# A change to a kernel

A Trainium2 kernel in raw Bass. Each change is traced through the code before it is run; then its result is given, and at the end why.

## The inputs

From the reference program:

~~~python
kernel_name = 'mk_adaln_d1_jaxref_r2_8c51b6'
~~~

The reference program's inputs, by name, type and shape:

~~~text
L0_attn_x: float32 [1, 8192, 512]
L0_attn_A: float32 [512, 16, 16]
L0_attn_Bm: float32 [512, 16]
L0_attn_Cm: float32 [512, 16]
L0_attn_Dm: float32 [512]
L0_attn_ln_w: float32 [512]
L0_attn_ln_b: float32 [512]
L0_attn_W_out: float32 [512, 512]
L0_attn_b_out: float32 [512]
L0_ffn_Win: float32 [512, 64]
L0_ffn_bin_: float32 [64]
L0_ffn_W1: float32 [64, 16]
L0_ffn_b1: float32 [64, 16]
L0_ffn_W2: float32 [64, 16]
L0_ffn_b2: float32 [64]
L0_ffn_Wout: float32 [64, 512]
L0_ffn_bout: float32 [512]
L0_c: float32 [1, 512]
L0_wmod: float32 [512, 3072]
~~~

## The kernel

This version passes the check below. Parts that the changes do not touch are left out, as marked.

~~~python
import numpy as np
import concourse.bass as bass
from concourse import mybir
from contextlib import ExitStack
P = 128
D = 512
T = 8192
NS = 16
L = P
NC = T // L
GC = P // NS
NG = D // GC
HALVES = 2
HG = NG // HALVES
HD = D // HALVES
OCT = HG // 8
LEVELS = 7
PW = L
H0 = L - NC
SCANS = 6
STEPS = LEVELS * OCT
SSTEPS = SCANS * OCT
HSTEPS = STEPS + SSTEPS
QB = D // P
M = 64
INNER = 16
EPS = 1e-5
TPS = 4
NT = NC // TPS
TPU = 2
NU = NC // TPU
UW = TPU * P
XS = 8
FP = 2
LAG = 4
RELU_RING = 4
XR = 14
XC = 6
CB = 8
NB = NC // CB
MOD_STEP = 8
LNB = 4
LNA = 8
BDR = 4
BW = 4 * NS
QD = range(0, P, BW)
def adaln_ssm_kernel(nc, x_in, A_in, Bm_in, Cm_in, Dm_in, lnw_in, lnb_in, Wo_in, bo_in,
                     Win_in, bin_in, W1_in, b1_in, W2_in, b2_in, Wout_in, bout_in, c_in, wmod_in, out):
    f32 = mybir.dt.float32
    bf16 = mybir.dt.bfloat16
    ALU = mybir.AluOpType
    ACT = mybir.ActivationFunctionType
    AX = mybir.AxisListType
    kscr = nc.dram_tensor("kernel_taps", [D, 2 * L], f32, kind="Internal").ap()
    x_t = x_in[0].rearrange("(c p) d -> p c d", p=P)
    out_t = out[0].rearrange("(c p) d -> p c d", p=P)
    ctx = ExitStack()
    with ctx:
        def sb(name, shape, dt=f32):
            return ctx.enter_context(nc.sbuf_tensor(name, shape, dt))
        def sem(name):
            return ctx.enter_context(nc.semaphore(name))
        XY = sb("XY", [P, NB, D // 2, CB, 2])
        def column(c):
            return XY[:, c // CB, :, c % CB, :]
        def rows_of(ap):
            return ap.rearrange("p (i a) -> p i a", a=2)
        def pair_of(i):
            return XY[:, :, i, :, :].rearrange("p b c a -> p b (c a)")
        def channel(d):
            return XY[:, :, d // 2, :, d % 2]
        def flat_block(b):
            return XY[:, b, :, :, :].rearrange("p i c a -> p (i c a)")
        A0 = sb("arenaA", [P, 8736])
        PV = A0[:, 0:HG * 144].rearrange("p (g w) -> p g w", w=144)
        WP = A0[:, 4608:4608 + HG * 129].rearrange("p (g w) -> p g w", w=129)
        C0 = sb("arenaC", [P, 8192])
        BDs = C0[:, 0:2048].rearrange("p (r g m) -> p r g m", r=BDR, g=8)
        BDTs = C0[:, 2048:4096].rearrange("p (r g m) -> p r g m", r=BDR, g=8)
        UR = C0[:, 4096:5120]
        ROWS = sb("ROWS", [P, 4, D])
        ident = sb("ident", [P, P])
        bcs = sb("bcs", [P, 256])
        mask8 = sb("mask8", [P, GC])
        par = sb("par", [P, 2])
        par4 = sb("par4", [P, 4])
        ST = sb("ST", [P, 3, NC])
        ccol = sb("ccol", [P, QB])
        DmT = sb("DmT", [P, QB])
        cbsb = sb("cbsb", [P, 2 * QB])
        lnwb = sb("lnwb", [P, 2 * QB])
        bs6 = sb("bs6", [P, 4, 6])
        half_neg = sb("half_neg", [P, 8])
        CA1, SA, GA, GB = (ROWS[:, i, :] for i in range(4))
        mean_x, rstd_x, nmr_x = (ST[:, i, :] for i in range(3))
        wm = [flat_block(4 + i // 2)[:, (i % 2) * 2048:(i % 2 + 1) * 2048].rearrange("p (k n) -> p k n", k=QB) for i in range(6)]
        crep = GB.rearrange("p (k m) -> p k m", k=4)
        bcn = bcs[:, 0:128]
        CST = bcs[:, 0:128]
        BCT = bcs[:, 128:256]
        CM = UR.rearrange("p (g c) -> p g c", c=4 * GC)
        Uring = C0[:, 5120:6144].rearrange("p (r w) -> p r w", r=2)
        ktz = C0[:, 6144:6656].rearrange("p (b w) -> p b w", b=2)
        BDH = UR.rearrange("p (r h c) -> p r h c", r=2, h=GC)
        Tring = C0[:, 5120:8192].rearrange("p (r h i) -> p r h i", r=3, h=GC)
        xst = [C0[:, 5120 + r * D:5120 + (r + 1) * D] for r in range(XC)]
        xst += [flat_block(NB - 1)[:, r * D:(r + 1) * D] for r in range(XR - XC)]
        def slot(c):
            return c % XR if c < NC - 2 else c - (NC - 2)
        def turn(c):
            return 16 * (c // XR + 1) if c < NC - 2 else 16 * ((NC - 3) // XR + 2)
        ktu = C0[:, 6656:6912].rearrange("p (b w) -> p b w", b=2)
        ktsa = C0[:, 6912:7168].rearrange("p (b w) -> p b w", b=2)
        kts = C0[:, 7168:7424]
        zT = A0[:, 0:2048].rearrange("p (r q t) -> p r q t", r=2, q=QB)
        x2T = A0[:, 2048:3072].rearrange("p (q t) -> p q t", q=QB)
        hatX = A0[:, 3072:4096].rearrange("p (t d) -> p t d", t=TPU)
        rr = A0[:, 4096:5120].rearrange("p (r t) -> p r t", r=RELU_RING)
        gS = GA.rearrange("p (r t) -> p r t", r=2)
        hatY = C0[:, 0:1024].rearrange("p (t d) -> p t d", t=TPU)
        xr = [C0[:, 1024 * i:1024 * (i + 1)].rearrange("p (t d) -> p t d", t=TPU) for i in (1, 4, 5, 6, 7)]
        xr += [A0[:, 1024 * i:1024 * (i + 1)].rearrange("p (t d) -> p t d", t=TPU) for i in range(5, 8)]
        WoN = C0[:, 0:2048].rearrange("p (o d) -> p o d", o=QB)
        WoT = C0[:, 2048:4096].rearrange("p (q d) -> p q d", q=QB)
        Grow = CA1
        tmp = SA
        b1row, b2row = C0[:, 0:512], C0[:, 512:1024]
        part = C0[:, 1024:1280].bitcast(bf16)
        WoutN = C0[:, 1280:1792]
        WoutS = GB
        WinS = sb("WinS", [P, QB, M])
# ... lines 132 to 136 left out
        SB = b1f[:, 128:192]
# ... lines 138 to 149 left out
        PS = ctx.enter_context(nc.psum_tensor("PS", [P, 8, 512], f32))
        def pv_ps(r):
            return PS[:, 2 * r:2 * r + 2, :].rearrange("p b (s w) -> p (b s) w", w=128)
        def w_ps(r):
            return PS[:, 4 + r, :].rearrange("p (g w) -> p g w", w=64)
        S = {}
        for name in ("consts", "ident_r", "ld_c", "ld_bc", "ld_A", "ld_small", "silu_r", "crep_r", "mod_mm", "mod_ev",
                     "bct_mm", "bct_ev", "par_r", "v0_r", "w0_r",
                     "bn_r", "rst_r", "xh_r", "dchain", "pchain", "em_r", "pick_r", "cst_mm", "cst_ev", "parca_r", "suf_r",
                     "ksa_r", "ktt_mm", "ktt_ev", "yb_mm", "yb_ev", "sv_r",
                     "bdp_r", "bdt_r", "lvl_mm", "lvl_ev", "scan_h", "cm_r", "kz_r", "k_mm", "w128_mm", "w128_ev", "kt_r", "k_saved",
                     "ut_mm", "ut_ev", "u_mm", "u_ev", "bdh_r", "o_mm", "t_mm", "y_ev", "bz_r",
                     "ld_wo", "wo_tr", "wo_ev", "ld_w", "prep_r", "prep_mm",
                     "ty_mm", "gelu_r", "o1_mm", "x2_r", "yst", "yr_r", "yh_r", "x2st", "x2rs", "xh2_r", "tx_mm", "xT_r",
# ... lines 164 to 167 left out
        t_ld = [sem(f"t_ld{r}") for r in range(3)]
        xc_ld = [sem(f"xc_ld{r}") for r in range(XS)]
        x_st = [sem(f"x_st{r}") for r in range(XS)]
        MOD_ORDER = [1, 0, 4, 3, 2, 5]
        H_A, H_B = range(INNER // 2), range(INNER // 2, INNER)
        def tiles_of(n):
            return range(NC * n // STEPS, NC * (n + 1) // STEPS)
        block = ctx.enter_context(nc.Block())
        @block.sync
        def _(sp):
            with nc.allow_non_contiguous_dma(reason="columns of a few hundred elements"):
                sp.dma_start(ccol[:, :], c_in[0].rearrange("(k p) -> p k", p=P)).then_inc(S["ld_c"], 16)
                sp.dma_start(bcn[0:64, :], Bm_in.rearrange("(g c) n -> g (c n)", c=GC)).then_inc(S["ld_bc"], 16)
                sp.dma_start(bcn[64:128, :], Cm_in.rearrange("(g c) n -> g (c n)", c=GC)).then_inc(S["ld_bc"], 16)
                wv = wmod_in.rearrange("(k p) n -> p k n", p=P)
            Av = A_in.rearrange("(g c) n m -> (c n) g m", c=GC)
            def load_A(half):
                sp.dma_start(PV[:, :, PW:PW + NS], Av[:, half * HG:(half + 1) * HG, :]).then_inc(S["ld_A"], 16)
            load_A(0)
            with nc.allow_non_contiguous_dma(reason="columns of a few hundred elements"):
                sp.dma_start(DmT[:, :], Dm_in.rearrange("(k p) -> p k", p=P)).then_inc(S["ld_small"], 16)
                sp.dma_start(lnwb[:, 0:QB], lnw_in.rearrange("(k p) -> p k", p=P)).then_inc(S["ld_small"], 16)
                sp.dma_start(lnwb[:, QB:], lnb_in.rearrange("(k p) -> p k", p=P)).then_inc(S["ld_small"], 16)
            def load_x(c):
                if c >= XR:
                    sp.wait_ge(S["xh_r"], (c - XR if c < NC - 2 else NC - 8 + slot(c)) + 1)
                sp.dma_start(xst[slot(c)], x_t[:, c, :]).then_inc(x_ld[slot(c)], 16)
            for c in range(NC):
                load_x(c)
                if c >= XR - 1 and (c - XR + 1) % 3 == 0 and (c - XR + 1) // 3 < 6:
# ... lines 198 to 200 left out
            def load_last_weights(g):
                with nc.allow_non_contiguous_dma(reason="columns of a few hundred elements"):
                    if g == 1:
                        sp.wait_ge(S["lvl_mm"], HALVES * HSTEPS)
                        sp.dma_start(WoN, Wo_in.rearrange("(o p) d -> p o d", p=P)).then_inc(S["ld_wo"], 16)
                    if g == 4:
                        sp.dma_start(WinS[:, :, :], Win_in.rearrange("(q p) m -> p q m", p=P)).then_inc(S["ld_w"], 16)
                    if g in (5, 6):
                        rows = slice(64 * (g - 5), 64 * (g - 4))
                        for dst, src in ((W1c, W1_in), (b1c, b1_in), (W2c, W2_in)):
                            sp.dma_start(dst[rows, :], src).then_inc(S["ld_w"], 16)
                    if g in (7, 8):
                        rows = slice(64 * (g - 7), 64 * (g - 6))
                        sp.dma_start(b2c[rows, :], b2_in.rearrange("(m a) -> m a", a=1)).then_inc(S["ld_w"], 16)
                        sp.dma_start(binc[rows, :], bin_in.rearrange("(m a) -> m a", a=1)).then_inc(S["ld_w"], 16)
                    if g == 11:
                        sp.wait_ge(S["wo_tr"], QB)
                        sp.dma_start(b1row, bo_in.partition_broadcast(P)).then_inc(S["ld_w"], 16)
                        sp.dma_start(b2row, bout_in.partition_broadcast(P)).then_inc(S["ld_w"], 16)
                    if g in (12, 13):
                        sp.dma_start(WoutN[64 * (g - 12):64 * (g - 11), :], Wout_in).then_inc(S["ld_w"], 16)
            for half in range(HALVES):
                if half:
                    sp.wait_ge(S["o_mm"], half * HG)
                    sp.wait_ge(S["bdh_r"], half * HG)
                    load_A(half)
                sp.wait_ge(S["kt_r"], 2 * (half + 1))
                sp.dma_start(kscr[half * HD:(half + 1) * HD, :].rearrange("(b p) w -> p b w", p=P), ktz).then_inc(S["k_saved"], 16)
                sp.wait_ge(S["k_saved"], 16 * (half + 1))
                sp.wait_ge(S["u_mm"], 8 * (half + 1))
                sp.wait_ge(S["yb_mm"], half + 1)
                for g in range(HG):
                    n = half * HG + g
                    if n >= 3:
                        sp.wait_ge(S["t_mm"], n - 2)
                    row = (half * HG + g) * GC
                    src = bass.AP(kscr.tensor, row * 2 * L, [[1, P], [2 * L, GC], [1, L]])
                    sp.dma_start(Tring[:, n % 3, :, :], src).then_inc(t_ld[n % 3], 16)
                    if half == HALVES - 1:
                        load_last_weights(g)
            sp.wait_ge(S["t_mm"], NG)
            sp.wait_ge(S["bdh_r"], NG)
            def load_unit(u):
                sp.dma_start(xr[u % XS], x_t[:, u * TPU:(u + 1) * TPU, :]).then_inc(xc_ld[u % XS], 16)
            for u in range(XS):
                if u == 0:
                    sp.wait_ge(S["prep_r"], 2)
                load_unit(u)
            for u in range(NU):
                b = u % XS
                sp.wait_ge(S["x3_r"], TPU * (u + 1))
                sp.dma_start(out_t[:, u * TPU:(u + 1) * TPU, :], xr[b]).then_inc(x_st[b], 16)
                if u + XS < NU:
                    sp.wait_ge(x_st[b], 16 * (u // XS + 1))
                    load_unit(u + XS)
            for b in range(XS):
                sp.wait_ge(x_st[b], 16 * ((NU - 1 - b) // XS + 1))
        @block.gpsimd
        def _(gp):
            nch = [0]
            def chain(ins):
                nch[0] += 1
                ins.then_inc(S["pchain"], 1)
                gp.wait_ge(S["pchain"], nch[0])
# ... lines 265 to 268 left out
            gp.memset(ones_bf[:, :], 1.0).then_inc(S["consts"], 1)
            chain(gp.memset(mask8[:, :], 1.0))
            chain(gp.affine_select(out=mask8[:, :], in_=mask8[:, :], compare_op=ALU.is_ge, fill=0.0, base=0,
                                   pattern=[[-NS, GC]], channel_multiplier=1))
            gp.affine_select(out=mask8[:, :], in_=mask8[:, :], compare_op=ALU.is_ge, fill=0.0, base=NS - 1,
                             pattern=[[NS, GC]], channel_multiplier=-1).then_inc(S["consts"], 1)
            gp.wait_ge(S["consts"], 3)
            def rstd_of(var, mean, rstd, nmr, w, done):
                chain(gp.tensor_scalar(rstd, var, EPS, 0.0, ALU.add, ALU.add))
                chain(gp.tensor_tensor(rstd, rstd, half_neg[:, 0:w], ALU.pow))
                chain(gp.tensor_tensor(nmr, mean, rstd, ALU.mult))
                gp.tensor_scalar(nmr, nmr, -1.0, 0.0, ALU.mult, ALU.add).then_inc(done, 1)
            def power_blocks(half, n):
                step = half * HSTEPS + n
# ... lines 283 to 286 left out
                if step >= BDR:
                    gp.wait_ge(S["lvl_mm"], step - BDR + 1)
                    gp.wait_ge(S["bdt_r"], step - BDR + 1)
                src = PV[:, 8 * (n % OCT):8 * (n % OCT) + 8, PW:PW + NS].unsqueeze(2).to_broadcast([P, 8, 4, NS])
                msk = par4[:, :].unsqueeze(1).unsqueeze(3).to_broadcast([P, 8, 4, NS])
                gp.tensor_tensor(BDs[:, step % BDR, :, :].rearrange("p g (a m) -> p g a m", m=NS), src, msk,
                                 ALU.mult).then_inc(S["bdp_r"], 1)
            gp.wait_ge(S["par_r"], 6)
            for half in range(HALVES):
                base = half * HSTEPS
                for n in range(STEPS):
                    power_blocks(half, n)
                    if half == 0:
                        for c in tiles_of(n):
                            c1 = 0 if c == 0 else c + 2
                            if c1 % LNB == 0 and c1 < NC:
                                gp.wait_ge(S["bn_r"], c1 + LNB)
                                cc = slice(c1, c1 + LNB)
                                rstd_of(rstd_x[:, cc], mean_x[:, cc], rstd_x[:, cc], nmr_x[:, cc], LNB, S["rst_r"])
                    if half == 0 and n == STEPS - 4:
                        gp.wait_ge(S["cst_mm"], 1)
                        chain(gp.memset(suffix, 1.0))
                        gp.affine_select(out=suffix, in_=suffix, compare_op=ALU.is_ge, fill=0.0, base=0,
                                         pattern=[[-1, P]], channel_multiplier=1).then_inc(S["suf_r"], 1)
                    if n == STEPS - 2:
                        if half == 0:
                            gp.wait_ge(S["bct_ev"], 1)
                        else:
                            gp.wait_ge(S["o_mm"], half * HG)
                        chain(gp.memset(CM, 0.0))
                        for m in range(4):
                            cb = BCT[:, 64 + half * HG + m:64 + (half + 1) * HG:4].unsqueeze(2).to_broadcast([P, HG // 4, GC])
                            gp.tensor_tensor(CM[:, m::4, GC * m:GC * m + GC], cb,
                                             mask8[:, :].unsqueeze(1).to_broadcast([P, HG // 4, GC]), ALU.mult).then_inc(S["cm_r"], 1)
                if half == 0:
                    gp.wait_ge(S["xh_r"], NC)
                else:
                    gp.wait_ge(S["t_mm"], half * HG)
                gp.memset(ktz, 0.0).then_inc(S["kz_r"], 1)
                for i in range(OCT):
                    power_blocks(half, STEPS + i)
                gp.wait_ge(S["k_mm"], half + 1)
                gp.memset(BDH[:, :, :, 0:1], 0.0).then_inc(S["bz_r"], 1)
                for i in range(OCT, SSTEPS):
                    power_blocks(half, STEPS + i)
                for g in range(HG):
                    n = half * HG + g
                    if g % 8 == 0:
                        gp.wait_ge(S["scan_h"], half * SSTEPS + SSTEPS - OCT + g // 8 + 1)
                    if g >= 2:
                        gp.wait_ge(S["o_mm"], n - 1)
                    gp.tensor_tensor(BDH[:, g % 2, :, 1:NC], PV[:, g, H0:H0 + NC - 1].unsqueeze(1).to_broadcast([P, GC, NC - 1]),
                                     mask8[:, :].unsqueeze(2).to_broadcast([P, GC, NC - 1]), ALU.mult).then_inc(S["bdh_r"], 1)
            def rstd_y(v):
                gp.wait_ge(S["yst"], v + 1)
                if v >= 2:
                    gp.wait_ge(S["yh_r"], TPS * (v - 1))
                rstd_of(mvy[:, :, 1], mvy[:, :, 0], sy[:, v % 2, 0, :], sy[:, v % 2, 1, :], TPS, S["yr_r"])
            def residual(u):
                gp.wait_ge(xc_ld[u % XS], 16 * (u // XS + 1))
                for t in range(TPU):
                    c = TPU * u + t
                    chain(gp.tensor_scalar(tmp, xr[u % XS][:, t, :], rstd_x[:, c:c + 1], nmr_x[:, c:c + 1], ALU.mult, ALU.add))
                    chain(gp.tensor_tensor(tmp, tmp, Grow, ALU.mult))
                    gp.tensor_tensor(xr[u % XS][:, t, :], xr[u % XS][:, t, :], tmp, ALU.add).then_inc(S["xres_r"], 1)
                    gp.wait_ge(S["xres_r"], c + 1)
            gp.wait_ge(S["prep_r"], 2)
            rstd_y(0)
            residual(0)
            rstd_y(1)
            residual(1)
            for u in range(NU):
                gp.wait_ge(S["x2st"], u + 1)
                if u >= 2:
# ... lines 361 to 364 left out
                    rstd_y(u // 2 + 2)
                if u + 2 < NU:
                    residual(u + 2)
        @block.scalar
        def _(act):
            act.wait_ge(S["ld_c"], 16)
            act.activation(ccol[:, :], ccol[:, :], ACT.Silu).then_inc(S["silu_r"], 1)
            act.wait_ge(S["bct_mm"], 1)
            act.activation(BCT, PS[:, 7, 0:128], ACT.Copy).then_inc(S["bct_ev"], 1)
            act.wait_ge(S["bct_ev"], 1)
            def normalise_x(c):
                act.wait_ge(S["rst_r"], c // LNB + 1)
                if c % CB == 0 and 4 <= c // CB < 7:
                    act.wait_ge(S["mod_mm"], 2 * (c // CB - 3))
                if c == NC - CB:
                    act.wait_ge(S["xh_r"], NC - CB)
                act.activation(column(c), rows_of(xst[slot(c)]), ACT.Identity, scale=rstd_x[:, c:c + 1],
                               bias=nmr_x[:, c:c + 1]).then_inc(S["xh_r"], 1)
            for half in range(HALVES):
                base = half * HSTEPS
                if half:
                    act.wait_ge(S["o_mm"], half * HG)
                    act.wait_ge(S["bdh_r"], half * HG)
                act.activation(PV[:, :, PW - 1], BCT[:, half * HG:(half + 1) * HG], ACT.Copy).then_inc(S["v0_r"], 1)
                act.activation(WP[:, :, L], BCT[:, 64 + half * HG:64 + (half + 1) * HG], ACT.Copy).then_inc(S["v0_r"], 1)
                for c in tiles_of(0) if half == 0 else ():
                    normalise_x(c)
                for n in range(STEPS):
                    if half == 0 and n + 1 < STEPS:
                        for c in tiles_of(n + 1):
                            normalise_x(c)
                    k, o, r, w = n // OCT, n % OCT, (base + n) % 2, 2 ** (n // OCT)
                    if half == 0 and n == STEPS - 4:
                        act.wait_ge(S["cst_mm"], 1)
                        act.activation(CST, PS[:, 6, 0:128], ACT.Copy).then_inc(S["cst_ev"], 1)
                    act.wait_ge(S["lvl_mm"], base + n + 1)
                    act.activation(PV[:, 8 * o:8 * o + 8, PW:PW + NS], pv_ps(r)[:, :, w:w + NS], ACT.Copy)
                    act.activation(PV[:, 8 * o:8 * o + 8, PW - 2 * w:PW - w], pv_ps(r)[:, :, 0:w], ACT.Copy)
                    act.activation(WP[:, 8 * o:8 * o + 8, L + 1 - 2 * w:L + 1 - w], w_ps(r)[:, :, 0:w], ACT.Copy).then_inc(S["lvl_ev"], 1)
                act.wait_ge(S["w128_mm"], half + 1)
                act.activation(WP[:, :, 0], PS[:, 5, 0:HG], ACT.Copy).then_inc(S["w128_ev"], 1)
                for q in range(8):
                    n = 8 * half + q
# ... lines 408 to 413 left out
                    if q == 5:
                        act.wait_ge(S["ktt_mm"], half + 1)
                        act.activation(kts, PS[:, 4, HD:2 * HD], ACT.Copy).then_inc(S["ktt_ev"], 1)
                act.wait_ge(S["yb_mm"], half + 1)
                act.wait_ge(S["sv_r"], half + 1)
                act.activation(PV[:, :, 0:GC], PS[:, 5, HD:2 * HD].rearrange("p (g h) -> p g h", h=GC), ACT.Copy).then_inc(S["yb_ev"], 1)
                for i in range(SSTEPS):
                    k, o, n = i // OCT, i % OCT, base + STEPS + i
                    r = n % 2
                    act.wait_ge(S["lvl_mm"], n + 1)
                    act.activation(PV[:, 8 * o:8 * o + 8, PW:PW + NS], pv_ps(r)[:, :, NC:NC + NS], ACT.Copy).then_inc(S["lvl_ev"], 1)
            def yhat(u):
                v = u * TPU // TPS
                act.wait_ge(S["yr_r"], v + 1)
                if u >= 1:
                    act.wait_ge(S["ty_mm"], 2 * u)
                for t in range(TPU):
                    i = (u * TPU + t) % TPS
                    act.activation(rows_of(hatY[:, t, :]), column(u * TPU + t), ACT.Identity, scale=sy[:, v % 2, 0, i:i + 1],
                                   bias=sy[:, v % 2, 1, i:i + 1]).then_inc(S["yh_r"], 1)
            def gelu(u):
                if u >= 2:
                    act.wait_ge(S["o1_mm"], TPU * (u - 1))
                for q in range(QB):
                    act.wait_ge(S["ty_mm"], 2 * u + q // 2 + 1)
                    act.activation(zT[:, u % 2, q, :].rearrange("p (t i) -> p t i", i=P),
                                   PS[:, q // 2, (q % 2) * UW:(q % 2 + 1) * UW].rearrange("p (t i) -> p t i", i=P)[:, :, ::-1],
                                   ACT.Gelu, scale=lnwb[:, q:q + 1], bias=lnwb[:, QB + q:QB + q + 1]).then_inc(S["gelu_r"], 1)
            def xhat2(u):
                act.wait_ge(S["x2rs"], u + 1)
                if u >= 1:
                    act.wait_ge(S["tx_mm"], 2 * u)
                for t in range(TPU):
                    act.activation(hatX[:, t, :], xr[u % XS][:, t, :], ACT.Identity, scale=s2[:, u % 2, 0, t:t + 1],
                                   bias=s2[:, u % 2, 1, t:t + 1]).then_inc(S["xh2_r"], 1)
            def x2_columns(u, bs):
                if u >= 1:
                    act.wait_ge(S["s_mm"], u)
                for b in bs:
                    act.wait_ge(S["tx_mm"], 2 * u + b + 1)
                    act.activation(x2T[:, 2 * b:2 * b + 2, :].rearrange("p q t -> p (q t)"), PS[:, 4, :],
                                   ACT.Copy).then_inc(S["xT_r"], 1)
            def relus(p, hs):
                act.wait_ge(S["s_mm"], FP * (p + 1))
                for h in hs:
                    n = INNER * p + h
                    if n >= RELU_RING:
                        act.wait_ge(S["ffn_r"], n - RELU_RING + 1)
                    act.activation(rr[:, h % RELU_RING, :], PS[:, 5, 0:FP * P], ACT.Relu, scale=W1c[:, h:h + 1],
                                   bias=b1c[:, h:h + 1]).then_inc(S["relu_r"], 1)
# ... lines 464 to 486 left out
        def _(dve):
            nch = [0]
            def chain(ins):
                nch[0] += 1
                ins.then_inc(S["dchain"], 1)
                dve.wait_ge(S["dchain"], nch[0])
            dve.wait_ge(S["silu_r"], 1)
            dve.tensor_copy(crep, ccol[:, :].unsqueeze(2).to_broadcast([P, QB, P])).then_inc(S["crep_r"], 1)
            dve.wait_ge(S["consts"], 3)
            for e in range(2):
                dve.reduce_sum(par[:, e:e + 1], mask8[:, e::2], AX.X).then_inc(S["par_r"], 1)
            for e in range(4):
                dve.reduce_sum(par4[:, e:e + 1], mask8[:, e::4], AX.X).then_inc(S["par_r"], 1)
            dve.wait_ge(S["par_r"], 6)
            dve.reduce_sum(em[:, 0:GC], ident[:, :].rearrange("p (j c) -> p c j", c=GC), AX.X).then_inc(S["em_r"], 1)
            dve.reduce_sum(em[:, GC:], ident[:, :].rearrange("p (j c) -> p j c", c=GC), AX.X).then_inc(S["em_r"], 1)
            dve.wait_ge(S["em_r"], 2)
            dve.tensor_copy(spread.rearrange("p (c n) -> p c n", n=NS), em[:, 0:GC].unsqueeze(2).to_broadcast([P, GC, NS])).then_inc(S["pick_r"], 1)
            def mod_rows(which):
                for i in which:
# ... lines 507 to 535 left out
            def stats_x(c):
                dve.wait_ge(x_ld[slot(c)], turn(c))
                if c >= 4:
                    dve.wait_ge(S["bn_r"], c - 3)
                chain(dve.bn_stats(bs6[:, c % 4, :], xst[slot(c)]))
                dve.bn_aggr(ST[:, 0:2, c], bs6[:, c % 4, :]).then_inc(S["bn_r"], 1)
            def power_mats(half, n):
                step = half * HSTEPS + n
                if step >= BDR:
                    dve.wait_ge(S["lvl_mm"], step - BDR + 1)
                dve.wait_ge(S["bdp_r"], step + 1)
                dve.transpose(BDTs[:, step % BDR, :, :], BDs[:, step % BDR, :, :]).then_inc(S["bdt_r"], 1)
            def y_out(n, g):
                dve.wait_ge(S["t_mm"], n + 1)
                if g == 0:
                    dve.wait_ge(S["yb_ev"], n // HG + 1)
                i = n * GC // 2
                for a in range(2):
                    dst = XY[:, :, i:i + GC // 2, :, a].rearrange("p b i c -> p i b c")
                    src = PS[:, g % 4, :].rearrange("p (i a b c) -> p a i b c", a=2, b=NB, c=CB)[:, a, :, :, :]
                    row = PV[:, g, a:GC:2].unsqueeze(2).unsqueeze(3).to_broadcast([P, GC // 2, NB, CB])
                    ins = dve.tensor_tensor(dst, src, row, ALU.add)
                ins.then_inc(S["y_ev"], 1)
            def split_row(row, dst, k):
                up = PS[:, 7, :]
                if k < 2:
                    chain(dve.tensor_copy(part, row))
                    chain(dve.tensor_copy(up, part))
                    chain(dve.scalar_tensor_tensor(out=row, in0=up, scalar=em[:, k:k + 1], in1=row, op0=ALU.mult, op1=ALU.add))
                else:
                    chain(dve.tensor_scalar(dst, row, em[:, 2:3], None, ALU.mult))
# ... lines 567 to 596 left out
            for half in range(HALVES):
                base = half * HSTEPS
                for n in range(STEPS):
# ... lines 600 to 603 left out
                    if half == 0:
# ... lines 605 to 609 left out
                        if n == MOD_STEP + 12:
                            dve.tensor_tensor(picked.rearrange("p (s j) -> p s j", j=NS), casa[:, :].unsqueeze(2).to_broadcast([P, 2 * QB, NS]),
                                              em[:, GC:].unsqueeze(1).to_broadcast([P, 2 * QB, NS]), ALU.mult).then_inc(S["pick_r"], 1)
                for i in range(OCT):
                    power_mats(half, STEPS + i)
                if half == 0:
                    dve.wait_ge(S["cst_ev"], 1)
                    for a in range(2):
                        dve.tensor_scalar(parca[:, a, :], CST[:, 0:NG], par[:, a:a + 1], None, ALU.mult).then_inc(S["parca_r"], 1)
                dve.wait_ge(S["lvl_ev"], base + STEPS)
                sums = SB[:, half * HG:(half + 1) * HG]
                for o in range(OCT):
                    ins = dve.reduce_sum(sums[:, 8 * o:8 * o + 8], PV[:, 8 * o:8 * o + 8, 0:L], AX.X)
                chain(ins)
                dve.tensor_tensor(sums, sums, CST[:, NG + half * HG:NG + (half + 1) * HG], ALU.mult).then_inc(S["sv_r"], 1)
                dve.wait_ge(S["k_mm"], half + 1)
                dve.wait_ge(S["kz_r"], half + 1)
# ... lines 627 to 630 left out
                for b in range(2):
                    dve.tensor_scalar(ktz[:, b, 0:L], ktu[:, b, :], casa[:, 2 * half + b:2 * half + b + 1], None, ALU.mult).then_inc(S["kt_r"], 1)
                for b in range(2):
                    dve.tensor_scalar(ktsa[:, b, :], ktu[:, b, :], casa[:, QB + 2 * half + b:QB + 2 * half + b + 1], None,
                                      ALU.mult).then_inc(S["ksa_r"], 1)
                dve.wait_ge(S["parca_r"], 2)
                dve.wait_ge(S["sv_r"], half + 1)
# ... lines 638 to 660 left out
                for g in range(HG):
                    if half == HALVES - 1 and 7 <= g < 7 + QB:
                        q = g - 7
                        dve.wait_ge(S["wo_tr"], q + 1)
                        dve.tensor_tensor(WoT[:, q, :], PS[:, 6 + q % 2, :], GA, ALU.mult).then_inc(S["wo_ev"], 1)
                    y_out(half * HG + g, g)
                    if half == HALVES - 1:
# ... lines 668 to 715 left out
            def second_residual(u):
                for t in range(TPU):
                    n = TPU * u + t
                    x3 = xr[u % XS][:, t, :]
                    dve.wait_ge(S["o2_mm"], n + 1)
                    dve.wait_ge(S["xh2_r"], n + 1)
                    dve.tensor_tensor(x3, x3, PS[:, 6 + t, :], ALU.add).then_inc(S["x3_r"], 1)
            dve.wait_ge(S["y_ev"], NG)
            y_stats(0, range(TPS))
            y_stats(1, range(TPS))
# ... lines 726 to 740 left out
        def _(pe):
# ... lines 742 to 746 left out
            def mod_row(i):
                j = MOD_ORDER[i]
                pe.wait_ge(ld_wm[j], 16)
                if i:
                    pe.wait_ge(S["mod_ev"], i)
                for k in range(QB):
                    mm = pe.matmul(PS[:, 6 + i % 2, :], crep[:, k, :], wm[i][:, k, :], start=(k == 0), stop=(k == QB - 1))
                mm.then_inc(S["mod_mm"], 1)
            for half in range(HALVES):
                base = half * HSTEPS
                pe.wait_ge(S["v0_r"], 2 * (half + 1))
                if half:
                    pe.wait_ge(S["y_ev"], half * HG)
                for n in range(STEPS):
                    k, o, r, w = n // OCT, n % OCT, (base + n) % 2, 2 ** (n // OCT)
# ... lines 762 to 764 left out
                    if half == 0 and n == STEPS - 6:
                        pe.wait_ge(S["pick_r"], 2)
                        pe.matmul(PS[:, 6, 0:128], spread, picked, start=True, stop=True).then_inc(S["cst_mm"], 1)
                    pe.wait_ge(S["bdt_r"], base + n + 1)
                    if base + n >= 2:
                        pe.wait_ge(S["lvl_ev"], base + n - 1)
                    for j in range(8):
# ... lines 772 to 775 left out
                        for e in QD:
                            mm = pe.matmul(w_ps(r)[e:e + BW, j, 0:w], BDs[e:e + BW, b, j, :], WP[e:e + BW, g, L + 1 - w:L + 1],
                                           start=True, stop=True)
                    mm.then_inc(S["lvl_mm"], 1)
                pe.wait_ge(S["lvl_ev"], base + STEPS)
                pe.wait_ge(S["cm_r"], 4 * (half + 1))
                for b in range(2):
                    for m in range(4):
                        for e in range(4):
                            g = (4 * b + e) * 4 + m
                            mm = pe.matmul(PS[32 * e:32 * e + 32, 4, b * P:(b + 1) * P], CM[:, g, :], PV[:, g, 0:L],
                                           start=(m == 0), stop=(m == 3))
                mm.then_inc(S["k_mm"], 1)
                pe.wait_ge(S["bdt_r"], base + STEPS + OCT)
                for g in range(HG):
                    for e in QD:
                        mm = pe.matmul(PS[e:e + BW, 5, g:g + 1], BDs[e:e + BW, (base + STEPS + g // 8) % BDR, g % 8, :],
                                       WP[e:e + BW, g, L:L + 1], start=True, stop=True)
                mm.then_inc(S["w128_mm"], 1)
                def input_mats(q):
                    n = 8 * half + q
                    if q >= 2:
                        pe.wait_ge(S["ut_ev"], n - 1)
                    for i in range(4):
                        mm = pe.transpose(PS[:, 6 + q % 2, i * P:(i + 1) * P], PV[:, 4 * q + i, 0:L], ident[:, :])
                    mm.then_inc(S["ut_mm"], 1)
                if half == 0:
                    pe.wait_ge(S["cst_ev"], 1)
                    pe.wait_ge(S["xh_r"], NC)
                input_mats(0)
                for q in range(8):
# ... lines 807 to 812 left out
                    for i in range(4):
                        for e in range(4):
                            d = (half * HG + 4 * q + i) * GC + 2 * e
                            mm = pe.matmul(PS[32 * e:32 * e + 32, q % 4, i * P:(i + 1) * P],
                                           Uring[:, q % 2, i * P + 32 * e:i * P + 32 * e + 32], pair_of(d // 2),
                                           start=True, stop=True)
                    mm.then_inc(S["u_mm"], 1)
                    if q == 4:
                        pe.wait_ge(S["ksa_r"], 2 * (half + 1))
                        for b in range(2):
                            mm = pe.transpose(PS[:, 4, HD + b * P:HD + (b + 1) * P], ktsa[:, b, :], ident[:, :])
                        mm.then_inc(S["ktt_mm"], 1)
                pe.wait_ge(S["ktt_ev"], half + 1)
                pe.wait_ge(S["suf_r"], 1)
                pe.matmul(PS[:, 5, HD:2 * HD], suffix, kts, start=True, stop=True).then_inc(S["yb_mm"], 1)
                pe.wait_ge(S["u_ev"], 8 * half + 6)
                for i in range(SSTEPS):
# ... lines 830 to 835 left out
                    for j in range(8):
                        g = 8 * o + j
                        for e in QD:
                            mm = pe.matmul(pv_ps(n % 2)[e:e + BW, j, 0:NS + NC], BDTs[e:e + BW, n % BDR, j, :],
                                           PV[e:e + BW, g, H0:PW + NS], start=True, stop=True)
                    mm.then_inc(S["lvl_mm"], 1)
                pe.wait_ge(S["scan_h"], (half + 1) * SSTEPS)
                pe.wait_ge(S["w128_ev"], half + 1)
                for g in range(HG):
                    n = half * HG + g
                    if half == HALVES - 1 and 6 <= g < 6 + QB:
                        q = g - 6
                        pe.wait_ge(S["ld_wo"], 16)
                        if q >= 2:
                            pe.wait_ge(S["wo_ev"], q - 1)
                        for o in range(QB):
                            mm = pe.transpose(PS[:, 6 + q % 2, o * P:(o + 1) * P], WoN[:, o, q * P:(q + 1) * P], ident[:, :])
                        mm.then_inc(S["wo_tr"], 1)
                    if half == HALVES - 1 and g == 18:
                        pe.wait_ge(S["ld_w"], 16 * 15)
                        for r in range(2):
                            for q in range(QB):
                                mm = pe.matmul(PS[64 * r:64 * r + 64, 5, 0:1], WinS[:, q, :], cbsb[:, 4 + q:5 + q], start=(q == 0), stop=(q == QB - 1))
                        mm.then_inc(S["prep_mm"], 1)
                    if g >= 4:
                        pe.wait_ge(S["y_ev"], n - 3)
                    pe.wait_ge(S["bdh_r"], n + 1)
                    if g == 0:
                        pe.wait_ge(S["bz_r"], half + 1)
                    pe.matmul(PS[:, g % 4, :], WP[:, g, 0:L], BDH[:, g % 2, :, :], start=True, stop=False,
                              skip_group_check=True).then_inc(S["o_mm"], 1)
                    pe.wait_ge(t_ld[n % 3], 16 * (n // 3 + 1))
                    for h in range(GC):
                        for a in range(0, P, 64):
                            mm = pe.matmul(PS[a:a + 64, g % 4, h * NC:(h + 1) * NC], Tring[:, n % 3, h, a:a + 64], channel(n * GC + h),
                                           start=False, stop=(h == GC - 1), skip_group_check=True)
                    mm.then_inc(S["t_mm"], 1)
            pe.wait_ge(S["wo_ev"], QB)
            pe.wait_ge(S["y_ev"], NG)
            pe.wait_ge(S["prep_r"], 2)
            def t_y(u, b):
                pe.wait_ge(S["yh_r"], TPU * (u + 1))
                if u >= 1:
                    pe.wait_ge(S["gelu_r"], QB * (u - 1) + 2 * (b + 1))
                for q in (2 * b, 2 * b + 1):
                    for t in range(TPU):
                        i = (q % 2) * UW + t * P
                        mm = pe.transpose(PS[:, b, i:i + P], hatY[:, t, q * P:(q + 1) * P], ident[:, :])
                mm.then_inc(S["ty_mm"], 1)
            def out1(u, t, qs):
                n = TPU * u + t
                if qs[0] == 0:
                    pe.wait_ge(S["gelu_r"], QB * (u + 1))
                    if u >= 1:
                        pe.wait_ge(S["x2_r"], n - TPU + 1)
                for q in qs:
                    pe.matmul(PS[:, 2 + t, :], zT[:, u % 2, q, t * P:(t + 1) * P], WoT[:, q, :], start=(q == 0), stop=False)
                if qs[-1] == QB - 1:
                    pe.matmul(PS[:, 2 + t, :], ones_bf[0:3, :], bias1[0:3, :], start=False, stop=True).then_inc(S["o1_mm"], 1)
            def t_x(u, b):
                pe.wait_ge(S["xh2_r"], TPU * (u + 1))
                if 2 * u + b >= 1:
                    pe.wait_ge(S["xT_r"], 2 * u + b)
                for q in (2 * b, 2 * b + 1):
                    for t in range(TPU):
                        i = (q % 2) * UW + t * P
                        mm = pe.transpose(PS[:, 4, i:i + P], hatX[:, t, q * P:(q + 1) * P], ident[:, :])
                mm.then_inc(S["tx_mm"], 1)
            def s_prod(u):
                pe.wait_ge(S["xT_r"], 2 * (u + 1))
                if u >= FP:
                    pe.wait_ge(S["relu_r"], INNER * (u // FP))
                for q in range(QB):
                    for a in range(2):
                        x = x2T[:, q, :].rearrange("p (t a i) -> p a t i", a=2, i=M)[:, a, :, :]
                        mm = pe.matmul(PS[M * a:M * a + M, 5, (u % FP) * P:(u % FP + 1) * P], WinS[:, q, :], x,
                                       start=(q == 0), stop=(q == QB - 1))
                mm.then_inc(S["s_mm"], 1)
            def out2(u):
                pe.wait_ge(S["ffn_r"], INNER * (u // FP + 1))
                if u >= 1:
                    pe.wait_ge(S["x3_r"], TPU * u)
                for t in range(TPU):
                    i = (u % FP) * P + t * M
                    for a in range(2):
                        pe.matmul(PS[M * a:M * a + M, 6 + t, :], gS[M * a:M * a + M, (u // FP) % 2, i:i + M], WoutS[M * a:M * a + M, :],
                                  start=True, stop=False)
                for t in range(TPU):
                    pe.matmul(PS[:, 6 + t, :], ones_bf[0:3, :], bias2[0:3, :], start=False, stop=True).then_inc(S["o2_mm"], 1)
            t_y(0, 0)
            t_y(0, 1)
            for u in range(NU + LAG):
# ... lines 928 to 946 left out
                if u % 2 == 0 and 2 <= u <= NU:
                    s_prod(u - 1)
def scan_add(dve, S, PV, pv_ps, half, base, i, ALU):
    k, o, n = i // OCT, i % OCT, base + STEPS + i
    w = 2 ** k
    dve.wait_ge(S["lvl_ev"], n + 1)
    st = PV[:, 8 * o:8 * o + 8, H0 + w:H0 + NC]
    dve.tensor_tensor(st, st, pv_ps(n % 2)[:, :, 0:NC - w], ALU.add).then_inc(S["scan_h"], 1)
_INS = ['L0_attn_x', 'L0_attn_A', 'L0_attn_Bm', 'L0_attn_Cm', 'L0_attn_Dm', 'L0_attn_ln_w', 'L0_attn_ln_b',
        'L0_attn_W_out', 'L0_attn_b_out', 'L0_ffn_Win', 'L0_ffn_bin_', 'L0_ffn_W1', 'L0_ffn_b1', 'L0_ffn_W2',
        'L0_ffn_b2', 'L0_ffn_Wout', 'L0_ffn_bout', 'L0_c', 'L0_wmod']
def kernel(**inputs):
# ... lines 959 to 964 left out
    for name in _INS:
        a = _np.ascontiguousarray(inputs[name])
        arrays[f"in_{name}"] = a
        args.append(nc.dram_tensor(f"in_{name}", a.shape, _mybir.dt.from_np(a.dtype), kind="ExternalInput").ap())
    res = nc.dram_tensor("out_0", (1, T, D), _mybir.dt.float32, kind="ExternalOutput").ap()
# ... lines 970 to 973 left out
~~~

## The check

Each version is built for the chip and then run in the instruction-level simulator with its race detector on. The run must end, and the outputs must be finite and agree with the reference within bounds. A version can fail by a data race, a semaphore race, a deadlock, NaN or inf, wrong values, a read of memory that it has not written, or a refusal by the build. The simulator fills memory that was never written with NaN and refuses most reads of bytes that still belong to an earlier tile.

## Change 1, to the kernel above

~~~diff
--- before.py
+++ after.py
@@ -51,7 +51,7 @@
     ALU = mybir.AluOpType
     ACT = mybir.ActivationFunctionType
     AX = mybir.AxisListType
-    kscr = nc.dram_tensor("kernel_taps", [D, 2 * L], f32, kind="Internal").ap()
+    kscr = nc.dram_tensor("kernel_taps", [D // 2, 2 * L, 2], f32, kind="Internal").ap()
     x_t = x_in[0].rearrange("(c p) d -> p c d", p=P)
     out_t = out[0].rearrange("(c p) d -> p c d", p=P)
     ctx = ExitStack()
@@ -101,8 +101,8 @@
         CM = UR.rearrange("p (g c) -> p g c", c=4 * GC)
         Uring = C0[:, 5120:6144].rearrange("p (r w) -> p r w", r=2)
         ktz = C0[:, 6144:6656].rearrange("p (b w) -> p b w", b=2)
-        BDH = UR.rearrange("p (r h c) -> p r h c", r=2, h=GC)
-        Tring = C0[:, 5120:8192].rearrange("p (r h i) -> p r h i", r=3, h=GC)
+        BDH = UR.rearrange("p (r h c) -> p r h c", r=4, h=4)
+        Tring = C0[:, 5120:8192].rearrange("p (r h i a) -> p r h i a", r=3, h=GC // 2, a=2)
         xst = [C0[:, 5120 + r * D:5120 + (r + 1) * D] for r in range(XC)]
         xst += [flat_block(NB - 1)[:, r * D:(r + 1) * D] for r in range(XR - XC)]
         def slot(c):
@@ -221,21 +221,26 @@
                         sp.dma_start(WoutN[64 * (g - 12):64 * (g - 11), :], Wout_in).then_inc(S["ld_w"], 16)
             for half in range(HALVES):
                 if half:
-                    sp.wait_ge(S["o_mm"], half * HG)
+                    sp.wait_ge(S["o_mm"], 2 * half * HG)
                     sp.wait_ge(S["bdh_r"], half * HG)
                     load_A(half)
                 sp.wait_ge(S["kt_r"], 2 * (half + 1))
-                sp.dma_start(kscr[half * HD:(half + 1) * HD, :].rearrange("(b p) w -> p b w", p=P), ktz).then_inc(S["k_saved"], 16)
-                sp.wait_ge(S["k_saved"], 16 * (half + 1))
+                with nc.allow_non_contiguous_dma(reason="taps of two channels side by side"):
+                    for b in range(2):
+                        first = (half * 2 + b) * M
+                        for a in range(2):
+                            sp.dma_start(kscr[first:first + M, 0:L, a], ktz[a:P:2, b, 0:L]).then_inc(S["k_saved"], 16)
+                tail = kscr[half * P:(half + 1) * P, L:2 * L, :].rearrange("i w a -> i (w a)").rearrange("i (b x) -> i b x", b=2)
+                sp.dma_start(tail, ktz[:, :, L:2 * L]).then_inc(S["k_saved"], 16)
+                sp.wait_ge(S["k_saved"], 80 * (half + 1))
                 sp.wait_ge(S["u_mm"], 8 * (half + 1))
                 sp.wait_ge(S["yb_mm"], half + 1)
                 for g in range(HG):
                     n = half * HG + g
                     if n >= 3:
                         sp.wait_ge(S["t_mm"], n - 2)
-                    row = (half * HG + g) * GC
-                    src = bass.AP(kscr.tensor, row * 2 * L, [[1, P], [2 * L, GC], [1, L]])
-                    sp.dma_start(Tring[:, n % 3, :, :], src).then_inc(t_ld[n % 3], 16)
+                    src = bass.AP(kscr.tensor, n * GC * 2 * L, [[2, P], [4 * L, GC // 2], [1, 2 * L]])
+                    sp.dma_start(Tring[:, n % 3, :, :, :].rearrange("p h i a -> p h (i a)"), src).then_inc(t_ld[n % 3], 16)
                     if half == HALVES - 1:
                         load_last_weights(g)
             sp.wait_ge(S["t_mm"], NG)
@@ -312,7 +317,7 @@
                         if half == 0:
                             gp.wait_ge(S["bct_ev"], 1)
                         else:
-                            gp.wait_ge(S["o_mm"], half * HG)
+                            gp.wait_ge(S["o_mm"], 2 * half * HG)
                         chain(gp.memset(CM, 0.0))
                         for m in range(4):
                             cb = BCT[:, 64 + half * HG + m:64 + (half + 1) * HG:4].unsqueeze(2).to_broadcast([P, HG // 4, GC])
@@ -333,10 +338,10 @@
                     n = half * HG + g
                     if g % 8 == 0:
                         gp.wait_ge(S["scan_h"], half * SSTEPS + SSTEPS - OCT + g // 8 + 1)
-                    if g >= 2:
-                        gp.wait_ge(S["o_mm"], n - 1)
-                    gp.tensor_tensor(BDH[:, g % 2, :, 1:NC], PV[:, g, H0:H0 + NC - 1].unsqueeze(1).to_broadcast([P, GC, NC - 1]),
-                                     mask8[:, :].unsqueeze(2).to_broadcast([P, GC, NC - 1]), ALU.mult).then_inc(S["bdh_r"], 1)
+                    if g >= 4:
+                        gp.wait_ge(S["o_mm"], 4 * ((n - 4) // 2 + 1))
+                    gp.tensor_tensor(BDH[:, g % 4, :, 1:NC], PV[:, g, H0:H0 + NC - 1].unsqueeze(1).to_broadcast([P, 4, NC - 1]),
+                                     par4[:, :].unsqueeze(2).to_broadcast([P, 4, NC - 1]), ALU.mult).then_inc(S["bdh_r"], 1)
             def rstd_y(v):
                 gp.wait_ge(S["yst"], v + 1)
                 if v >= 2:
@@ -383,7 +388,7 @@
             for half in range(HALVES):
                 base = half * HSTEPS
                 if half:
-                    act.wait_ge(S["o_mm"], half * HG)
+                    act.wait_ge(S["o_mm"], 2 * half * HG)
                     act.wait_ge(S["bdh_r"], half * HG)
                 act.activation(PV[:, :, PW - 1], BCT[:, half * HG:(half + 1) * HG], ACT.Copy).then_inc(S["v0_r"], 1)
                 act.activation(WP[:, :, L], BCT[:, 64 + half * HG:64 + (half + 1) * HG], ACT.Copy).then_inc(S["v0_r"], 1)
@@ -857,18 +862,25 @@
                             for q in range(QB):
                                 mm = pe.matmul(PS[64 * r:64 * r + 64, 5, 0:1], WinS[:, q, :], cbsb[:, 4 + q:5 + q], start=(q == 0), stop=(q == QB - 1))
                         mm.then_inc(S["prep_mm"], 1)
-                    if g >= 4:
-                        pe.wait_ge(S["y_ev"], n - 3)
-                    pe.wait_ge(S["bdh_r"], n + 1)
                     if g == 0:
                         pe.wait_ge(S["bz_r"], half + 1)
-                    pe.matmul(PS[:, g % 4, :], WP[:, g, 0:L], BDH[:, g % 2, :, :], start=True, stop=False,
-                              skip_group_check=True).then_inc(S["o_mm"], 1)
+                    if g % 2 == 0:
+                        if g >= 4:
+                            pe.wait_ge(S["y_ev"], n - 2)
+                        pe.wait_ge(S["bdh_r"], n + 2)
+                        for i in range(2):
+                            if i:
+                                pe.wait_ge(S["o_mm"], 2 * n + 2)
+                            for e in range(2):
+                                gi, ci = g + e, slice(256 * (i ^ e), 256 * (i ^ e) + 256)
+                                ri = slice(BW * (i ^ e), BW * (i ^ e) + BW)
+                                pe.matmul(PS[:, gi % 4, ci], WP[ri, gi, 0:L], BDH[ri, gi % 4, :, :], start=True, stop=False,
+                                          skip_group_check=True).then_inc(S["o_mm"], 1)
                     pe.wait_ge(t_ld[n % 3], 16 * (n // 3 + 1))
                     for h in range(GC):
                         for a in range(0, P, 64):
-                            mm = pe.matmul(PS[a:a + 64, g % 4, h * NC:(h + 1) * NC], Tring[:, n % 3, h, a:a + 64], channel(n * GC + h),
-                                           start=False, stop=(h == GC - 1), skip_group_check=True)
+                            mm = pe.matmul(PS[a:a + 64, g % 4, h * NC:(h + 1) * NC], Tring[:, n % 3, h // 2, a:a + 64, h % 2],
+                                           channel(n * GC + h), start=False, stop=(h == GC - 1), skip_group_check=True)
                     mm.then_inc(S["t_mm"], 1)
             pe.wait_ge(S["wo_ev"], QB)
             pe.wait_ge(S["y_ev"], NG)
~~~

### Trace

1. Hunks in order.
   - `kscr` goes from [512, 256] to [256, 256, 2], the same size.
   - `BDH` becomes 4 slots x 4 heads x 64 on `UR`. `Tring` keeps 3 slots but puts two channels side by side.
   - sync: the half wait on `o_mm` doubles; five stores of 16 on `k_saved` replace one, waited at 80 per half; the `Tring` load gets a new source pattern.
   - gpsimd: the `o_mm` wait before clearing `CM` doubles; `BDH` is built with `par4` in slot `g % 4`, with a new `o_mm` wait.
   - scalar: the half wait on `o_mm` doubles.
   - tensor: one K=128 matmul per group becomes two K=64 matmuls, issued for pairs of groups into banks `g % 4` and `(g + 1) % 4`, with four `o_mm` increments per pair. The tap matmuls read the new `Tring` index.

2. Does the interleaved DRAM layout hold the right taps? Channel d is pair d//2, side d%2, and sits at flat (d//2)*512 + 2w + a. `ktz[a:P:2, b, 0:L]` is channel half*256 + b*128 + 2j + a, so the pair is half*128 + b*64 + j. `first = (half * 2 + b) * M` gives half*128 + b*64. These match, with 64 rows on both sides. The source steps partitions in dim 0 only, and the 4-byte runs on the DRAM side stand under `allow_non_contiguous_dma`: 8192 runs per store, 512 per engine at k=16. This is legal.

3. The tail store takes 128 pair rows, w 128..255, both sides: 256 contiguous elements per row, split as 2 x 128. Its source `ktz[:, :, L:2 * L]` is [128, 2, 128], all zeros from `gp.memset(ktz, 0.0)`, so the order inside does not matter. The vector engine waits for `kz_r` before `kt_r` rises, and sync waits for `kt_r`, which orders the zeros before the stores.

4. `k_saved`: 4 + 1 stores, 80 for half 0 and 160 after half 1. Half 1 issues only after 80 was met, and only the full total is waited for. Out-of-order completion of the five therefore does no harm.

5. Load: the offset n*8*2*128 = 2048n equals pair 4n times 512. The pattern gives 2p + 512h + x, so slot element [p, h, i, a] holds tap p+i of channel 8n + 2h + a. The largest offset in a pair is 254 + 255 = 509, below 512. Widths: 4*256 = 1024 floats, three slots fill 5120..8191. The reader uses `h // 2` and `h % 2`, the same channel as `channel(n * GC + h)`. Slot reuse keeps `t_mm >= n - 2`. Slot 1 overlays `ktz`, and the `k_saved` wait precedes it.

6. Is the block-diagonal right? `par4[:, e]` sums `mask8[:, e::4]`, so it is 1 where (p//16)%4 = e. On partitions 0..63 head e is selected, on 64..127 head 4+e. Rows 0..63 go to columns 0..255 and rows 64..127 to 256..511, through `i ^ e`. As products, the four matmuls cover exactly what the old two did. Operands are fp32 in SBUF with both start partitions equal, 0 or 64, and N=256 fits a bank. `par4` was written before `par_r` reached 6, and gpsimd waits for that.

7. `BDH` slots and deadlock. At g=0..3 there is no `o_mm` wait. In both halves `k_mm` precedes the memset and the writes, so `CM` has been read. At n=4 and n=5 the wait is 4; pair (0,1) brings `o_mm` to 4. At n=36 and 37 it is 4*17 = 68, the count after pair (32,33). At n=62 and 63 it is 120, the count after pair (58,59). The tensor engine then waits `bdh_r >= n + 2`, which needs only completed pairs, so no cycle forms. The half waits are 64 = 32*2. The column-0 memset is covered by `bz_r`.

8. PSUM reuse: pair n waits `y_ev >= n - 2`, so groups n-4 and n-3 have been evacuated from its two banks. At g=4 that is y_ev 2, which needs t_mm 2, issued earlier. In half 1, `y_ev >= 32` covers the first two pairs. Scan reads of banks 0..3 end before `scan_h` reaches its total.

9. Row tiles: trip i=0 writes bank g from rows 0..63 and bank g+1 from rows 64..127; trip i=1 swaps them after `o_mm >= 2n + 2`. The count before pair n is 2n, so that wait is met exactly when both i=0 matmuls finish. Two row tiles never write one bank at once in the pair.

10. Do the written-bits survive the second trip? For n=0, trip i=0, e=0: `PS[:, 0, 0:256]` with `start=True` clears bank 0's bits on all four quadrants and sets columns 0..255. Trip i=1, e=0: `PS[:, 0, 256:512]`, again `start=True`. By the Trainium skill's PSUM page, such a matmul clears the bits of the whole 2 KiB bank on every quadrant it writes, not just its own columns; the data stays. It writes 128 partitions, so all quadrants are cleared. Afterwards only columns 256..511 of bank 0 have bits set.

11. The tap matmuls follow with `start=False`: `PS[a:a + 64, g % 4, h * NC:(h + 1) * NC]`. For g=0, h=0..3 lies in columns 0..255, where the bit is clear, so the result overwrites the carried-state product instead of adding. For h=4..7 it adds. In bank 1, i=0 wrote 256..511 and i=1 wrote 0..255 with `start=True`, so there h=4..7 lose their state product. Each head and 64-row half receives one tap matmul, so nothing restores the term.

12. Can anything hide this? `skip_group_check=True` turns off the group check and does not change the bits. No order of execution helps, since the `o_mm` wait fixes i=1 after i=0. A middle pair (n=30) and the last (n=62) follow the same path. `y_out` adds only `PV[:, g, a:GC:2]` and stores to `XY`. Half of the channels in every group lose the contribution of all earlier chunks for chunks 1..63. The remaining values are finite.

13. Unprinted parts (power_blocks, mod_rows, y_stats, first_residual, ffn, last_weights, kernel) are not needed for this finding.

14. Weighing: layout, counts, slots and bank reuse close. The fault in steps 10 and 11 is certain on every schedule and raises no error by itself. The forecast is a completed run with finite outputs in which four of eight channels per group miss the state term, well outside a reference bound.

Verdict before the run: it gives wrong values (chance of passing: 4 in 100).

### Result

The version passed the check.

## Why change 1 passed

A near version failed with a data race:

~~~text
PsumBankConflict: PSUM bank conflict (core 0): PE WRITE(PS) and the earlier PE WRITE(PS) both use PSUM bank 0, partitions 0-31, and nothing orders them: the earlier instruction is PE instruction #1566 and engine PE is only synchronized with PE instructions through #1565. PSUM collision: two Tensor Engine matmuls from different row tiles (stationary operands at SBUF partitions 0 and 64, tiling mode 64x128) write the same PSUM bank quadrant (partitions 0-127 and 0-127) without ordering. The PE array runs different row tiles of one tiling mode concurrently; on trn2 this is NRT error 1004 (PSUM_COLLISION) at 4 or more fp32 columns per matmul and silently wrong sums at 1-2 columns.
[cut]
~~~

From that version to this one (the hunks that bear on the fault; 3 others are left out):

~~~diff
--- before.py
+++ after.py
@@ -340,5 +340,5 @@
                         gp.wait_ge(S["scan_h"], half * SSTEPS + SSTEPS - OCT + g // 8 + 1)
                     if g >= 4:
-                        gp.wait_ge(S["o_mm"], n - 3)
+                        gp.wait_ge(S["o_mm"], 4 * ((n - 4) // 2 + 1))
                     gp.tensor_tensor(BDH[:, g % 4, :, 1:NC], PV[:, g, H0:H0 + NC - 1].unsqueeze(1).to_broadcast([P, 4, NC - 1]),
                                      par4[:, :].unsqueeze(2).to_broadcast([P, 4, NC - 1]), ALU.mult).then_inc(S["bdh_r"], 1)
@@ -870,10 +870,11 @@
                         pe.wait_ge(S["bdh_r"], n + 2)
                         for i in range(2):
+                            if i:
+                                pe.wait_ge(S["o_mm"], 2 * n + 2)
                             for e in range(2):
                                 gi, ci = g + e, slice(256 * (i ^ e), 256 * (i ^ e) + 256)
                                 ri = slice(BW * (i ^ e), BW * (i ^ e) + BW)
-                                mm = pe.matmul(PS[:, gi % 4, ci], WP[ri, gi, 0:L], BDH[ri, gi % 4, :, :], start=True, stop=False,
-                                               skip_group_check=True)
-                        mm.then_inc(S["o_mm"], 2)
+                                pe.matmul(PS[:, gi % 4, ci], WP[ri, gi, 0:L], BDH[ri, gi % 4, :, :], start=True, stop=False,
+                                          skip_group_check=True).then_inc(S["o_mm"], 1)
                     pe.wait_ge(t_ld[n % 3], 16 * (n // 3 + 1))
                     for h in range(GC):
~~~

The easiest place to break was the pair of K=64 products that meet in one bank. For `g = 0`, trip `i = 0`, `e = 0` writes `PS[:, 0, 0:256]` from rows 0-63, and trip `i = 1`, `e = 0` writes `PS[:, 0, 256:512]` from rows 64-127: different row tiles, same bank and quadrants. Within a trip, `i ^ e` sends the two row tiles to banks `g` and `g + 1`.

Between trips, `pe.wait_ge(S["o_mm"], 2 * n + 2)` orders them. Earlier pairs leave `2 * n`, and only the two trip-0 matmuls can supply the next two increments. The near version lacked that wait and incremented once per pair. Its message names stationary partitions 0 and 64 in bank 0, unordered. The deciding rule, that different row tiles of one tiling mode must not write one bank quadrant together, is in the message and on the PSUM skill page. The count change carries to `4 * ((n - 4) // 2 + 1)`: for n = 4 it is 4, met after pair (0,1).

The pass does not follow from the skill page's other rule. There the second `start=True` clears the bits of the whole bank, so taps would overwrite half the state products. Likely the lost term is within bounds. On a chip: not run.

The trace in hindsight. Step 12, "Can anything hide this?", and step 14, "well outside a reference bound", went wrong as a forecast of the check. Steps 10 and 11 took the skill page's whole-bank clearing from `start=True` on `PS[:, gi % 4, ci]`, and the size of the lost state term was never estimated. The printed code gives no value for that size, but it shows that the author relies on both column halves surviving: two `start=True` writes, then `start=False` taps over all 512 columns. That marks a point where the size of the lost term had to be estimated, so "well outside a reference bound" was too strong.

As a statement about trn2, steps 10 and 11 agree with the skill page, and the pass does not refute them. Step 9 reached the wait that the near version's failure confirms. The counts in steps 2, 4, 5 and 7 (8192 runs, 80, 509, 68, 120, 64) recount correctly.

To carry over. When a full-height matmul is split into row tiles, check that a completion wait or an explicit drain separates different row tiles of one tiling mode writing the same PSUM bank quadrant. Check separately each `start=True` on part of a bank that still awaits accumulation, and keep the chip's whole-bank clearing apart from what a simulator pass shows.
